# A change to a kernel

A Trainium2 kernel in raw Bass. Each change is traced through the code before it is run; then its result is given, and at the end why.

## The inputs

From the reference program:

~~~python
kernel_name = 'mk_seq_postln_d1_jaxref_r8_5db406'
~~~

The reference program's inputs, by name, type and shape:

~~~text
L0_attn_hidden_states: float32 [1, 2048, 128]
L0_attn_Wq: float32 [128, 256]
L0_attn_Wk: float32 [128, 256]
L0_attn_Wv: float32 [128, 1024]
L0_attn_Wo: float32 [1024, 128]
L0_ffn_P_w: float32 [64, 128]
L0_ffn_U1: float32 [12, 64]
L0_ffn_U2: float32 [12, 64]
L0_ffn_U3: float32 [12, 64]
L0_ffn_W1: float32 [12, 128, 128]
L0_ffn_W2: float32 [12, 128, 128]
L0_ffn_b2: float32 [12, 128]
~~~

## The kernel

This version passes the check below. Parts that the changes do not touch are left out, as marked.

~~~python
from contextlib import ExitStack
import numpy as np
import concourse.bass as bass
from concourse import mybir
F32 = mybir.dt.float32
F32R = mybir.dt.float32r
ALU = mybir.AluOpType
ACT = mybir.ActivationFunctionType
AX_X = mybir.AxisListType.X
AX_XY = mybir.AxisListType.XY
T, D = 2048, 128
NH, DK, DV = 16, 16, 64
P = 128
NCH = T // P
GRP = 512
CPG = GRP // P
NGRP = T // GRP
NA = DK + 1
NF = NA * (NA + 1) // 2
NX = NF - P
KFW = P + 32
ND = NF // NA - 1
DE = DV + 1
VW = DE + 1
HALVES = (slice(0, P // 2), slice(P // 2, P))
NG = 4
HPB = 7
REST0 = 2 * DE + 2
EPS_Z, EPS_LN = 1e-12, 1e-5
NE, NR, TOPK = 12, 3, 3
EU = 4
NU = NE // EU
ZW = NE + 5
SENT = 3.0e38
LAST = NCH - 1
C_FORM, C_COL = 2 * P, 2 * P + KFW
UNITS = ("q0", "q1", "k0", "k1")
def slot_head(s):
    d, p, gg, jj = s // 8, (s % 8) // 4, (s % 4) // 2, s % 2
    return 4 * (2 * d + gg) + 2 * p + jj
def shape_constants():
# ... lines 42 to 65 left out
    sentinels = np.tile(-SENT / 2.0 ** np.arange(5, dtype=np.float32), (P, NR, 1)).astype(np.float32)
    return c, sentinels
def block_kernel(nc, x, xT, wqk, wkv, wo, p_w, uT, w1T, w2T, b2, consts, sents, out):
    with ExitStack() as ctx:
        def sb(name, shape, dt=F32):
            return ctx.enter_context(nc.sbuf_tensor(name, shape, dt))
        def sem(name):
            return ctx.enter_context(nc.semaphore(name))
        s01 = ctx.enter_context(nc.psum_tensor("s01", [P, 2, 512], F32))
        abcd = ctx.enter_context(nc.psum_tensor("abcd", [P, 4, 512], F32))
        ef = ctx.enter_context(nc.psum_tensor("ef", [P, 2, 512], F32))
        bank = [s01[:, 0], s01[:, 1]] + [abcd[:, b] for b in range(4)] + [ef[:, 0], ef[:, 1]]
        A, B, C, DB = bank[2:6]
        EB, FB = bank[6:8]
        x_all = sb("x_all", [P, NCH, D])
        xT_all = sb("xT_all", [D, T])
        wqk_sb = sb("wqk_sb", [D, 4, P])
# ... lines 83 to 88 left out
        cst = sb("cst", [P, C_COL + 10])
        ident, mask = cst[:, 0:P], cst[:, P:2 * P]
        form = cst[:, C_FORM:C_COL]
        main_bias, rest_bias, one_col, eps_col = (cst[:, C_COL + i:C_COL + i + 1] for i in range(4))
        parity = [cst[:, C_COL + 4 + e:C_COL + 5 + e] for e in range(2)]
        block = [cst[:, C_COL + 6 + e:C_COL + 7 + e] for e in range(2)]
        three_col = cst[:, C_COL + 8:C_COL + 9]
        power_col = cst[:, C_COL + 9:C_COL + 10]
        ve, ove = sb("ve", [P, 1]), sb("ove", [P, 1])
        pw_sb = sb("pw_sb", [64, D])
        uT_sb = sb("uT_sb", [64, NR * NE])
        route_w = sb("route_w", [D, NR * NE])
        b2_sb = sb("b2_sb", [NE, D])
        sent_sb = sb("sent_sb", [P, NR, 5])
        x1_all = sb("x1_all", [P, NCH, D])
        x1T = sb("x1T", [D, 2, P])
        z_all = sb("z_all", [P, NCH, NR, ZW])
        zm_all = sb("zm_all", [P, NCH, NR, ZW])
        top_all = sb("top_all", [P, NCH, NR, 8])
        ex = sb("ex", [P, NR, NE])
        chosen = sb("chosen", [P, NR, NE])
        wsum = sb("wsum", [P, NR])
        wr = sb("wr", [P, NR])
        mix_all = sb("mix_all", [P, NCH, NR, NE])
        qk = [sb(f"qk{b}", [P, 6, GRP]) for b in range(2)]
        part_hi, part_lo = (sb(f"qk_{n}", [P, 6, P], F32R) for n in ("hi", "lo"))
# ... lines 115 to 128 left out
        yn = sb("yn", [P, NH, DV])
        yT = sb("yT", [P, NH * DV // P, P])
        stats = sb("stats", [P, 6])
        mv = sb("mv", [P, 2])
        table_probe, table_out = sb("table_probe", [P, 1]), sb("table_out", [P, 2 * NCH + 2])
        rs = sb("rs", [P, 1])
        w1_hi, w1_lo, w2_hi, w2_lo = (sb(n, [D, NE * D], F32R) for n in ("w1_hi", "w1_lo", "w2_hi", "w2_lo"))
        x1_hi, x1_lo = (sb(f"x1T_{n}", [D, P], F32R) for n in ("hi", "lo"))
        prod1, prod2 = (sb(n, [P, NE // 2 + 1, D, 2]) for n in ("prod1", "prod2"))
        steady = prod1[:].rearrange("p a d b -> p (a d b)")[:, 0:GRP]
        hsum, hh = sb("hsum", [P, D]), sb("hh", [P, D])
        hT_hi, hT_lo = sb("hT_hi", [P, P], F32R), sb("hT_lo", [P, P], F32R)
        cT = sb("cT", [NE, P])
        ostats = sb("ostats", [P, 6])
        omv, ors, oshift = sb("omv", [P, 2]), sb("ors", [P, 1]), sb("oshift", [P, 1])
        in_mask = sem("loaded_masks")
        in_qk, in_xT, in_kv, in_cst, in_routers, in_x, in_wo, in_w1, in_w2, in_b2 = (
            sem(f"loaded_{n}") for n in ("wqk_and_first_x", "xT", "wkv", "consts", "routers", "x", "wo", "w1", "w2", "b2"))
        init_v, init_g = sem("init_vector"), sem("init_gpsimd")
        unit_done, qk_ready, qk_ready_v = sem("unit_done"), sem("qk_ready"), sem("qk_ready_vector")
        qf_done, qx_done, s_done, k_done, v_done = (sem(n) for n in ("qf_done", "qx_done", "s_done", "k_done", "v_done"))
        y_done, st_done, dl_done, yt_done, wo_done = (sem(n) for n in ("y_done", "st_done", "dl_done", "yt_done", "wo_done"))
        x1t_done, z_done, rw_done = sem("x1t_done"), sem("z_done"), sem("rw_done")
        qf_ready, qx_ready, sq_ready, v_ready = sem("qf_ready"), sem("qx_ready"), sem("sq_ready"), sem("v_ready")
        st_ready, yt_ready, rs_ready, x1t_ready = sem("st_ready"), sem("yt_ready"), sem("rs_ready"), sem("x1t_ready")
        at_ready, k2_ready, kd_ready, kp_ready = sem("at_ready"), sem("k2_ready"), sem("kd_ready"), sem("kp_ready")
        yn_ready, var_ready, x1_ready = sem("yn_ready"), sem("var_ready"), sem("x1_ready")
        dl_ready, z_ready, x_parts_ready, rw_ready = sem("dl_ready"), sem("z_ready"), sem("x_parts_ready"), sem("rw_ready")
        ks_ready, kc_ready = sem("ksum_ready"), sem("key_const_ready")
        zsaved, wkv_ready, dve_step = sem("z_saved"), sem("wkv_parts_ready"), sem("dve_step")
        tops_ready, shifted, exp_ready = sem("tops_ready"), sem("logits_shifted"), sem("exp_ready")
        marks_ready, picked, sum_ready, mix_ready = (sem(n) for n in ("marks_ready", "picked", "sum_ready", "mix_ready"))
        l1_done, l2_done, turned, b2_done = (sem(n) for n in ("l1_done", "l2_done", "turned", "b2_done"))
        x1_hi_ready, x1_lo_ready = sem("x1T_hi_ready"), sem("x1T_lo_ready")
        w1_hi_ready, w1_lo_ready, w2_hi_ready, w2_lo_ready = (sem(f"{n}_ready") for n in ("w1_hi", "w1_lo", "w2_hi", "w2_lo"))
        prod1_v, prod1_a, hsum_ready, h_ready = (sem(n) for n in ("prod1_vector", "prod1_scalar", "hsum_ready", "h_ready"))
        took, h_lo_ready, b2_ready = sem("took"), sem("hidden_lo_ready"), sem("b2_ready")
        prod2_v, prod2_a, y_ready = (sem(n) for n in ("prod2_vector", "prod2_scalar", "y_ready"))
        ovar_ready, ors_ready, o_ready, out_saved = (sem(n) for n in ("ovar_ready", "ors_ready", "o_ready", "out_saved"))
        pool_step, table_ready = sem("pool_step"), sem("table_ready")
        steady_ready = sem("steady_ready")
        last_mix_turned, last_mix_took, last_o_ready = sem("last_mix_turned"), sem("last_mix_took"), sem("last_o_ready")
        wqk_ready, x_unit_ready = sem("wqk_parts_ready"), sem("x_unit_parts_ready")
        form_ready, parts_ready = sem("form_ready"), sem("qk_parts_ready")
        N_INIT_G = 5
        IN_PARTS = 3
        G_PARTS = 2
        LAG = 1
        FIRST_BANKS = [(C, FB, B)] * (NCH - 2) + [(C, DB, B), (bank[0], bank[1], EB)]
        SECOND_BANKS = [(DB, EB, C)] * (NCH - 2) + [(C, DB, B), (bank[0], DB, B)]
        ORDER, ORDER2 = (2, 0, 1), (2, 1, 0)
        KEY_BANK = [bank[0]] + [A] * (NCH - 1)
        VALUE_BANKS = [(EB, bank[1])] + [(C, B)] * (NCH - 1)
        X1_BANK = [DB] * (NCH - 1) + [A]
        TURN_Y_BANKS = [(A, EB)] * (NCH - 1) + [(A, bank[0])]
        def first_count(c, u):
            return NU * c + ORDER.index(u) + 1
        def second_count(c, u):
            return NU * c + ORDER2.index(u) + 1
        def unit_chunk(U):
            return max(0, U - 6)
        with nc.Block() as block_:
            @block_.sync
            def _(sp):
# ... lines 193 to 200 left out
                sp.dma_start(sent_sb[:], sents).then_inc(in_routers, 16)
                sp.dma_start(b2_sb[:], b2).then_inc(in_b2, 16)
                sp.wait_ge(wkv_ready, 2)
                sp.dma_start(w_raw[:], w1T).then_inc(in_w1, 16)
                sp.dma_start(x_all[:], x.rearrange("(c p) d -> p c d", p=P)).then_inc(in_x, 16)
                sp.dma_start(w2_raw[:], w2T).then_inc(in_w2, 16)
                for c in range(NCH):
                    if c < LAST:
                        sp.wait_ge(o_ready, c + 1)
                    else:
                        sp.wait_ge(last_o_ready, 1)
                    sp.dma_start(out[c * P:(c + 1) * P, :], x1_all[:, c]).then_inc(out_saved, 16)
                sp.wait_ge(out_saved, 16 * NCH)
            @block_.tensor
            def _(pe):
                def keep_steady(dst, columns, rows=steady):
                    nc.tensor.matmul(dst[:, 0:columns], rows[:, 0:P], rows[:, 0:columns], start=True, stop=True)
                def project_unit(U, dst):
                    G, u = U // 4, U % 4
                    if G >= G_PARTS:
                        if U == 4 * G_PARTS:
                            pe.wait_ge(wqk_ready, 2)
                        if u == 0:
                            pe.wait_ge(x_unit_ready, 2 * (G - G_PARTS + 1))
                        in_parts(dst[:], wqk_hi[:, u], wqk_lo[:, u], xu_hi, xu_lo, slice(0, GRP)).then_inc(unit_done, 1)
                        return
                    nc.tensor.matmul(dst[:], wqk_sb[:, u], xT_all[:, G * GRP:(G + 1) * GRP],
                                     start=True, stop=True).then_inc(unit_done, 1)
                def project_first(u, dst):
                    if u == 0:
                        pe.wait_ge(in_qk, 32)
                    nc.tensor.matmul(dst[:, 0:P], wqk_sb[:, u], xT_all[:, 0:P], start=True, stop=True).then_inc(unit_done, 1)
                def project_rest(u, dst):
                    if u == 0:
                        pe.wait_ge(in_xT, 16)
                    nc.tensor.matmul(dst[:, P:GRP], wqk_sb[:, u], xT_all[:, P:GRP], start=True, stop=True).then_inc(unit_done, 1)
                def wait_qk(n):
                    G = n // CPG
                    pe.wait_ge(qk_ready_v, 3 if n else 2)
                    pe.wait_ge(qk_ready, 5 + 4 * G if n else 2)
                def query_features(n):
# ... lines 242 to 256 left out
                    if n >= 2:
                        pe.wait_ge(z_ready, n - 1)
                    if n >= 2:
                        pe.wait_ge(dl_ready, n - 1)
                    b, cols = (n // CPG) % 2, slice((n % CPG) * P, (n % CPG + 1) * P)
                    for i, part in enumerate((part_hi, part_lo) if n >= IN_PARTS else (None,)):
                        for g in range(4):
# ... lines 264 to 267 left out
                            else:
                                mm = nc.tensor.matmul(abcd[:, g, :], form[rows, 0:P], qk[b][rows, 0:4, cols],
                                                      start=True, stop=True, skip_group_check=True)
                    mm.then_inc(qf_done, 1)
                def query_rest(n):
                    pe.wait_ge(qf_ready, 2 * n + 2)
                    b, cols = (n // CPG) % 2, slice((n % CPG) * P, (n % CPG + 1) * P)
                    for j in range(4):
                        for g in range(4):
                            rows = slice(32 * g, 32 * g + 32)
                            mm = nc.tensor.matmul(abcd[32 * j:32 * j + 32, g, 0:P], form[rows, P:KFW], qk[b][rows, j, cols],
                                                  start=True, stop=True, skip_group_check=True)
                    mm.then_inc(qx_done, 1)
                def scores(n):
                    pe.wait_ge(qx_ready, n + 1)
                    b, cols = (n // CPG) % 2, slice((n % CPG) * P, (n % CPG + 1) * P)
                    products = ((part_hi, part_hi), (part_hi, part_lo), (part_lo, part_hi)) if n >= IN_PARTS else ((None, None),)
                    for t in range(2):
                        for i, (kp, qp) in enumerate(products):
                            for g in range(4):
# ... lines 288 to 291 left out
                                else:
                                    mm = nc.tensor.matmul(dst, qk[b][rows, 4 + t, cols], qk[b][rows, 2 * t:2 * t + 2, cols],
                                                          start=True, stop=True, skip_group_check=True)
                    mm.then_inc(s_done, 1)
                def in_parts(dst, xp_hi, xp_lo, w_hi, w_lo, cols):
                    nc.tensor.matmul(dst, xp_hi[:, 0:P], w_hi[:, cols], start=True, stop=False)
                    nc.tensor.matmul(dst, xp_hi[:, 0:P], w_lo[:, cols], start=False, stop=False)
                    return nc.tensor.matmul(dst, xp_lo[:, 0:P], w_hi[:, cols], start=False, stop=True)
                def keys(n):
                    if n:
                        pe.wait_ge(at_ready, 2 * n + 1)
                    pe.wait_ge(x_parts_ready, 2 * n + 2)
                    in_parts(KEY_BANK[n][:, 0:NH * DK], x_hi, x_lo, wkv_hi, wkv_lo, slice(NH * DV, NH * DV + NH * DK)).then_inc(k_done, 1)
                def values(n, u):
                    if u == 0:
                        if n:
                            pe.wait_ge(at_ready, 2 * n + 2)
                        else:
                            pe.wait_ge(wkv_ready, 2)
                        pe.wait_ge(x_parts_ready, 2 * n + 2)
                    in_parts(VALUE_BANKS[n][u][:], x_hi, x_lo, wkv_hi, wkv_lo, slice(u * 512, (u + 1) * 512)).then_inc(v_done, 1)
                def attend(k, d):
                    if d == 0:
# ... lines 315 to 319 left out
                        if k > LAG:
                            pe.wait_ge(prod2_v, 2 * (k - LAG) - 1)
                            pe.wait_ge(b2_ready, k - LAG)
                    else:
                        pe.wait_ge(yn_ready, 2 * k + 1)
# ... lines 325 to 340 left out
                    if k:
# ... lines 342 to 344 left out
                        for g in (2 * d, 2 * d + 1):
                            for p in range(2):
                                c = (g % 2) * 2 * DE
                                mm = nc.tensor.matmul(ef[:, p, c:c + 2 * DE], qx[HALVES[p], g, :],
                                                      sx[HALVES[p], g].rearrange("p a b -> p (a b)"),
                                                      start=False, stop=True, skip_group_check=True)
                    mm.then_inc(y_done, 1)
                def grow_state(k, b, heads=range(HPB)):
                    if b == 0:
# ... lines 354 to 361 left out
                    if heads[-1] == HPB - 1:
                        mm.then_inc(st_done, 1)
                def grow_delta(k):
                    if k < LAST:
# ... lines 366 to 370 left out
                    for g in range(4):
                        for j in range(4):
                            h, c = 4 * g + j, REST0 + g * DE
                            mm = nc.tensor.matmul(DB[32 * j:32 * j + 32, c:c + VW], kf[:, h, P:KFW], v1[:, h, :],
                                                  start=False, stop=True, skip_group_check=True)
                    mm.then_inc(dl_done, 1)
                def turn_y(k, u):
                    pe.wait_ge(yn_ready, 2 * k + u + 1)
                    if u == 0:
                        pe.wait_ge(qf_ready, 2 * min(k + 1, LAST) + 1)
                    if k == 0:
                        pe.wait_ge(in_mask, 16)
                    y2 = yn[:].rearrange("p h e -> p (h e)")
                    for j in range(4):
                        mm = nc.tensor.transpose(TURN_Y_BANKS[k][u][:, j * P:(j + 1) * P], y2[:, (4 * u + j) * P:(4 * u + j + 1) * P], ident)
                    mm.then_inc(yt_done, 1)
                def project_y(k):
                    if k == 0:
                        pe.wait_ge(in_wo, 16)
                    for j in range(NH * DV // P):
                        if j % 4 == 0:
                            pe.wait_ge(yt_ready, 2 * k + j // 4 + 1)
                        mm = nc.tensor.matmul(EB[:, 0:D], yT[:, j, :], wo_sb[:, j, :],
                                              start=(j == 0), stop=(j == NH * DV // P - 1))
                    mm.then_inc(wo_done, 1)
                def turn_x1(k):
                    pe.wait_ge(x1_ready, k + 1)
                    if k < LAST:
                        pe.wait_ge(dl_ready, k + 1)
                    nc.tensor.transpose(X1_BANK[k][:, 0:P], x1_all[:, k], ident).then_inc(x1t_done, 1)
                def route(k):
                    pe.wait_ge(x1t_ready, k + 1)
                    pe.wait_ge(kd_ready, min(k + 2, LAST))
                    nc.tensor.matmul(A[:, P:P + NR * NE], x1T[:, k % 2], route_w[:], start=True, stop=True).then_inc(z_done, 1)
                def first(c, u):
                    pe.wait_ge(x1_hi_ready, c + 1)
                    pe.wait_ge(x1_lo_ready, c + 1)
                    if c == 0:
                        pe.wait_ge(w1_lo_ready, NU)
                    in_parts(FIRST_BANKS[c][u][:], x1_hi, x1_lo, w1_hi, w1_lo, slice(u * EU * D, (u + 1) * EU * D)).then_inc(l1_done, 1)
                def turn(c):
                    pe.wait_ge(h_ready, c + 1)
                    pe.wait_ge(mix_ready, c + 1)
                    nc.tensor.transpose(FB[:, 2 * P:3 * P], hh[:], ident)
                    nc.tensor.transpose(FB[0:NE, 3 * P:4 * P], mix_all[:, c, 2, :], ident).then_inc(turned, 1)
                def turn_last_mix():
                    pe.wait_ge(mix_ready, LAST + 1)
                    pe.wait_ge(b2_ready, LAST)
                    nc.tensor.transpose(FB[0:NE, 3 * P:4 * P], mix_all[:, LAST, 2, :], ident).then_inc(last_mix_turned, 1)
                def turn_last_hidden():
                    pe.wait_ge(h_ready, LAST + 1)
                    pe.wait_ge(b2_ready, LAST + 1)
                    nc.tensor.transpose(FB[:, 2 * P:3 * P], hh[:], ident).then_inc(turned, 1)
                def bias2(c):
                    if c == 0:
                        pe.wait_ge(in_b2, 16)
                    if c < LAST:
                        pe.wait_ge(took, c + 1)
                        pe.wait_ge(h_lo_ready, c + 1)
                    else:
                        pe.wait_ge(last_mix_took, 1)
                    nc.tensor.matmul(FB[:, 0:D], cT[:], b2_sb[:], start=True, stop=True).then_inc(b2_done, 1)
                def second(c, u):
                    pe.wait_ge(h_lo_ready, c + 1)
                    if c == 0:
                        pe.wait_ge(w2_lo_ready, NU)
                    in_parts(SECOND_BANKS[c][u][:], hT_hi, hT_lo, w2_hi, w2_lo, slice(u * EU * D, (u + 1) * EU * D)).then_inc(l2_done, 1)
                def chunk(k):
                    n, c = k + 1, k - LAG
                    if k:
                        route(c)
                    attend(k, 0)
                    if k == 0:
                        for u in range(4):
# ... lines 445 to 459 left out
                    if k == 0:
                        pe.wait_ge(in_routers, 16 * 3)
                        nc.tensor.matmul(FB[:, 0:NR * NE], pw_sb[:], uT_sb[:], start=True, stop=True).then_inc(rw_done, 1)
                    grow_state(k, 0, range(4 if k else 0, HPB))
                    pe.wait_ge(yt_ready, 2 * k + 1)
# ... lines 465 to 522 left out
                first(f, 0)
                pe.wait_ge(z_ready, g)
                turn_y(g, 0)
                attend(g, 1)
# ... lines 527 to 529 left out
                pe.wait_ge(prod1_v, 2 * f + 2)
                turn(f)
                keep_steady(A, 512, xT_all)
                turn_x1(g)
                bias2(f)
                route(g)
                pe.wait_ge(prod1_a, f + 1)
                second(f, 2)
                second(f, 1)
                first(g, 2)
                pe.wait_ge(yt_ready, 2 * g + 2)
                first(g, 0)
                first(g, 1)
                second(f, 0)
                turn_last_mix()
                keep_steady(A, 512, xT_all)
                bias2(g)
                keep_steady(A, 512, xT_all)
                turn_last_hidden()
                keep_steady(A, 512, xT_all)
                pe.wait_ge(prod2_a, f + 2)
                second(g, 2)
                pe.wait_ge(prod2_v, 2 * f + 1)
                second(g, 1)
                pe.wait_ge(prod1_v, 2 * g + 2)
                second(g, 0)
            @block_.scalar
            def _(act):
                def take_unit(U, src):
                    G, u = U // 4, U % 4
                    act.wait_ge(unit_done, U + 5)
                    if G >= 2 and u == 0:
                        act.wait_ge(s_done, CPG * (G - 1))
                    if u >= 2:
                        nc.scalar.activation(qk[G % 2][:, 2 + u, :], src[:], ACT.Copy).then_inc(qk_ready, 1)
                    else:
                        for e in range(2):
                            last = nc.scalar.activation(qk[G % 2][:, 2 * u + e, :], src[:], ACT.Copy, scale=parity[e])
                        last.then_inc(qk_ready, 1)
                def take_first(u):
                    act.wait_ge(unit_done, u + 1)
                    nc.scalar.activation(qk[0][:, 2 + u, 0:P], abcd[:, u, 0:P], ACT.Copy).then_inc(qk_ready, 1)
                def take_rest(u):
                    act.wait_ge(unit_done, 4 + u + 1)
                    if u >= 2:
                        nc.scalar.activation(qk[0][:, 2 + u, P:GRP], abcd[:, u, P:GRP], ACT.Copy).then_inc(qk_ready, 1)
                    else:
                        for e in range(2):
                            last = nc.scalar.activation(qk[0][:, 2 * u + e, P:GRP], abcd[:, u, P:GRP], ACT.Copy, scale=parity[e])
                        last.then_inc(qk_ready, 1)
                def query_squares(n):
                    act.wait_ge(qf_done, n + 1)
                    for p in range(2):
                        nc.scalar.activation(qf[n % 2][:, 8 * p:8 * p + 8, :],
                                             abcd[:, 2 * p:2 * p + 2, :].rearrange("p g (j n) -> p (g j) n", j=4),
                                             ACT.Square, bias=main_bias).then_inc(qf_ready, 1)
                def rest_squares(n):
                    act.wait_ge(qx_done, n + 1)
                    nc.scalar.activation(qx[:], abcd[:, :, 0:P], ACT.Square, bias=rest_bias).then_inc(qx_ready, 1)
                def score_squares(n, p):
                    act.wait_ge(s_done, n + 1)
                    pair = abcd[:, 2 * p:2 * p + 2, :]
                    nc.scalar.activation(pair, pair, ACT.Square, bias=one_col, scale=0.25).then_inc(sq_ready, 1)
                def take_values(n, u):
                    act.wait_ge(v_done, 2 * n + u + 1)
                    nc.scalar.activation(v1[:, 8 * u:8 * u + 8, 0:DV], VALUE_BANKS[n][u][:].rearrange("p (h e) -> p h e", e=DV),
                                         ACT.Copy).then_inc(v_ready, 1)
                def take_state(k, b):
                    act.wait_ge(st_done, 2 * k + b + 1)
                    nc.scalar.activation(st[:, HPB * b:HPB * (b + 1), 0:DE],
                                         s01[:, b, 0:HPB * DE].rearrange("p (h e) -> p h e", e=DE), ACT.Copy).then_inc(st_ready, 1)
                def take_turned_y(k, u):
                    act.wait_ge(yt_done, 2 * k + u + 1)
                    nc.scalar.activation(yT[:, 4 * u:4 * u + 4, :], TURN_Y_BANKS[k][u][:].rearrange("p (j n) -> p j n", j=4),
                                         ACT.Copy).then_inc(yt_ready, 1)
                def take_turned_x1(k):
                    act.wait_ge(x1t_done, k + 1)
                    nc.scalar.activation(x1T[:, k % 2], X1_BANK[k][:, 0:P], ACT.Copy).then_inc(x1t_ready, 1)
                    if k:
                        act.wait_ge(l1_done, NU * k)
                    act.wait_ge(x1t_ready, k + 1)
                    nc.scalar.activation(x1_hi[:], x1T[:, k % 2], ACT.Copy).then_inc(x1_hi_ready, 1)
                def routing_exp(c):
                    act.wait_ge(shifted, c + 1)
                    nc.scalar.activation(ex[:], ex[:], ACT.Exp).then_inc(exp_ready, 1)
                loads = [0]
                def load_table(function):
                    nc.scalar.activation(table_out[:, loads[0]:loads[0] + 1], table_probe[:], function)
                    loads[0] += 1
                def first_products(c):
                    act.wait_ge(mix_ready, c + 1)
                    act.wait_ge(l1_done, first_count(c, 2))
                    if c:
                        act.wait_ge(hsum_ready, c)
                    src = FIRST_BANKS[c][2]
                    for j in range(EU):
                        last = nc.scalar.activation(prod1[:, EU + j // 2, :, j % 2], src[:, j * D:(j + 1) * D], ACT.Copy,
                                                    scale=mix_all[:, c, 0, 2 * EU + j:2 * EU + j + 1])
                    last.then_inc(prod1_a, 1)
                def gelu(c):
                    act.wait_ge(hsum_ready, c + 1)
                    if c:
                        act.wait_ge(turned, c)
                    nc.scalar.activation(hh[:], hsum[:], ACT.Gelu).then_inc(h_ready, 1)
                def take_hidden(c):
                    act.wait_ge(turned, c + 1)
                    if c:
                        act.wait_ge(l2_done, NU * c)
                        act.wait_ge(b2_done, c)
                    last = nc.scalar.activation(hT_hi[:], FB[:, 2 * P:3 * P], ACT.Copy)
                    if c < LAST:
                        last = nc.scalar.activation(cT[:], FB[0:NE, 3 * P:4 * P], ACT.Copy)
                    last.then_inc(took, 1)
                def take_last_mix():
                    act.wait_ge(last_mix_turned, 1)
                    act.wait_ge(b2_done, LAST)
                    nc.scalar.activation(cT[:], FB[0:NE, 3 * P:4 * P], ACT.Copy).then_inc(last_mix_took, 1)
                def second_products(c, u=2):
                    act.wait_ge(l2_done, second_count(c, u))
                    if c:
                        act.wait_ge(y_ready, c if c < LAST else c - 1)
                    src, prod = SECOND_BANKS[c][u], prod2 if c < LAST else prod1
                    for j in range(EU):
                        last = nc.scalar.activation(prod[:, 2 * u + j // 2, :, j % 2], src[:, j * D:(j + 1) * D], ACT.Copy,
                                                    scale=mix_all[:, c, 1, u * EU + j:u * EU + j + 1])
                    last.then_inc(prod2_a, 1)
                def output(c):
                    act.wait_ge(ors_ready, c + 1)
                    nc.scalar.activation(x1_all[:, c], x1_all[:, c], ACT.Identity, bias=oshift[:], scale=ors[:]).then_inc(o_ready, 1)
                def take_keys(n):
                    act.wait_ge(k_done, n + 1)
                    if n:
                        act.wait_ge(kp_ready, 2 * n)
                        act.wait_ge(kd_ready, n)
                    nc.scalar.activation(k2[:].rearrange("p h (c i) -> p h c i", c=2)[:, :, :, 0:DK],
                                         KEY_BANK[n][:, 0:NH * DK].rearrange("p (h i) -> p h i", i=DK).unsqueeze(2).broadcast_to([P, NH, 2, DK]),
                                         ACT.Copy).then_inc(k2_ready, 1)
                def key_constant(n):
                    act.wait_ge(ks_ready, n + 1)
                    if n:
                        act.wait_ge(dl_done, n)
                    nc.scalar.activation(kf[:, :, DK], ksum[:], ACT.Identity, bias=three_col, scale=-1.0).then_inc(kc_ready, 1)
# ... lines 672 to 733 left out
                load_table(ACT.Gelu)
                first_products(f)
                take_turned_y(g, 0)
                take_turned_y(g, 1)
                gelu(f)
                take_hidden(f)
                take_turned_x1(g)
                load_table(ACT.Exp)
                routing_exp(g)
                second_products(f)
                first_products(g)
                second_products(f, 0)
                take_last_mix()
                load_table(ACT.Gelu)
                gelu(g)
                take_hidden(g)
                output(f - 1)
                second_products(g)
                output(f)
            @block_.vector
            def _(dve):
                steps = [0]
                def step(ins):
                    steps[0] += 1
                    ins.then_inc(dve_step, 1)
                    dve.wait_ge(dve_step, steps[0])
                def take_query_unit(u, count, cols):
                    dve.wait_ge(unit_done, count)
                    for e in range(2):
                        last = nc.vector.tensor_scalar(qk[0][:, 2 * u + e, cols], abcd[:, u, cols], parity[e], None, ALU.mult)
                    last.then_inc(qk_ready_v, 1)
                def normalize(k, d):
                    ob = ef[:, :, 0:4 * DE].rearrange("p b (h e) -> p b h e", e=DE)
                    slots = slice(8 * d, 8 * d + 8)
                    dn, rd = (t[:, slots].rearrange("p (b h) -> p b h", b=2) for t in (den, rden))
                    dve.wait_ge(y_done, 2 * k + d + 1)
                    if k:
                        dve.wait_ge(yt_done, 2 * k)
                    step(nc.vector.tensor_scalar(dn, ob[:, :, :, DV], 2 * EPS_Z, None, ALU.add))
                    step(nc.vector.reciprocal(rd, dn))
                    nc.vector.tensor_tensor(yn[:, slots].rearrange("p (b h) e -> p b h e", b=2), ob[:, :, :, 0:DV],
                                            rd.unsqueeze(3).broadcast_to([P, 2, 4, DV]), ALU.mult).then_inc(yn_ready, 1)
                def mask_scores(n, p):
                    heads = slice(8 * p, 8 * p + 8)
                    if n == 0 and p == 0:
                        dve.wait_ge(in_mask, 16)
                    dve.wait_ge(sq_ready, 2 * n + p + 1)
                    nc.vector.scalar_tensor_tensor(out=at[:, heads, :],
                                                   in0=abcd[:, 2 * p:2 * p + 2, :].rearrange("p g (j n) -> p (g j) n", j=4), scalar=1.0,
                                                   in1=mask.unsqueeze(1).broadcast_to([P, 8, P]),
                                                   op0=ALU.add, op1=ALU.mult).then_inc(at_ready, 1)
# ... lines 785 to 797 left out
                def add_delta(k):
                    dve.wait_ge(dl_done, k + 1)
                    nc.vector.tensor_tensor(st[:, 14:16, 0:DE], DB[:, 0:2 * DE].rearrange("p (h e) -> p h e", e=DE),
                                            st[:, 14:16, 0:DE], ALU.add)
                    rest = DB[:, REST0:REST0 + NG * DE].rearrange("p (g e) -> p g e", e=DE)
                    for e in range(2):
                        last = nc.vector.scalar_tensor_tensor(out=sx[:, :, e, :], in0=rest, scalar=block[e], in1=sx[:, :, e, :],
                                                              op0=ALU.mult, op1=ALU.add)
                    last.then_inc(dl_ready, 1)
                def add_residual(k):
                    if k == 0:
                        dve.wait_ge(in_x, 16)
                    dve.wait_ge(wo_done, k + 1)
                    step(nc.vector.tensor_tensor(EB[:, 0:D], EB[:, 0:D], x_all[:, k], ALU.add))
                    step(nc.vector.bn_stats(stats[:], EB[:, 0:D]))
                    nc.vector.bn_aggr(mv[:], stats[:]).then_inc(var_ready, 1)
                def norm(k):
                    dve.wait_ge(rs_ready, k + 1)
                    nc.vector.tensor_scalar(x1_all[:, k], EB[:, 0:D], mv[:, 0:1], rs[:], ALU.subtract, ALU.mult).then_inc(x1_ready, 1)
                def take_routes(k):
                    dve.wait_ge(z_done, k + 1)
                    nc.vector.tensor_copy(z_all[:, k, :, 0:NE], A[:, P:P + NR * NE].rearrange("p (r e) -> p r e", e=NE))\
                      .then_inc(z_ready, 1)
                def find_tops(k):
                    z, top = z_all[:, k], top_all[:, k]
                    dve.wait_ge(z_ready, k + 1)
                    for r in range(NR):
                        mx = nc.vector.max(out=top[:, r, :], in_=z[:, r, 0:NE])
                    mx.then_inc(tops_ready, 1)
                def choose(k):
                    z, zm, top = z_all[:, k], zm_all[:, k], top_all[:, k]
                    dve.wait_ge(tops_ready, k + 1)
                    step(nc.vector.tensor_reduce(out=top[:, :, TOPK:8], in_=sent_sb[:].unsqueeze(3), axis=AX_X, op=ALU.max))
                    for r in range(NR):
                        mr = nc.vector.match_replace(out=zm[:, r, :], in_to_replace=top[:, r, :], in_values=z[:, r, :], imm_value=SENT)
                    mr.then_inc(marks_ready, 1)
                def routing_sum(c):
                    dve.wait_ge(picked, c + 1)
                    step(nc.vector.reduce_sum(wsum[:], ex[:], AX_X))
                    nc.vector.reciprocal(wr[:], wsum[:]).then_inc(sum_ready, 1)
                def scale_unit(prod, u, src, weights):
                    return nc.vector.tensor_tensor(prod[:, 2 * u:2 * u + 2].rearrange("p a d b -> p a b d"),
                                                   src[:].rearrange("p (a b d) -> p a b d", a=2, b=2),
                                                   weights.rearrange("p (a b) -> p a b", b=2).unsqueeze(3).broadcast_to([P, 2, 2, D]),
                                                   ALU.mult)
                def first_mult(c, u):
                    dve.wait_ge(mix_ready, c + 1)
                    dve.wait_ge(l1_done, first_count(c, u))
                    scale_unit(prod1, u, FIRST_BANKS[c][u], mix_all[:, c, 0, EU * u:EU * (u + 1)])\
                      .then_inc(prod1_v, 1)
                def first_sum(c):
                    dve.wait_ge(prod1_v, 2 * c + 2)
                    dve.wait_ge(prod1_a, c + 1)
                    if c:
                        dve.wait_ge(h_ready, c)
                    nc.vector.reduce_sum(hsum[:], prod1[:, 0:NE // 2].rearrange("p a d b -> p d a b"), AX_XY).then_inc(hsum_ready, 1)
                def hidden_low(c):
                    dve.wait_ge(took, c + 1)
                    if c:
                        dve.wait_ge(l2_done, NU * c)
                    nc.vector.tensor_tensor(hT_lo[:], FB[:, 2 * P:3 * P], hT_hi[:], ALU.subtract).then_inc(h_lo_ready, 1)
                def add_bias2(c):
                    dve.wait_ge(b2_done, c + 1)
                    if c and c < LAST:
                        dve.wait_ge(y_ready, c)
                    prod = prod2 if c < LAST else prod1
                    nc.vector.tensor_tensor(prod[:, NE // 2, :, 0], FB[:, 0:D], x1_all[:, c], ALU.add).then_inc(b2_ready, 1)
                def second_mult(c, u):
                    dve.wait_ge(l2_done, second_count(c, u))
                    scale_unit(prod2 if c < LAST else prod1, u, SECOND_BANKS[c][u], mix_all[:, c, 1, EU * u:EU * (u + 1)])\
                      .then_inc(prod2_v, 1)
                def second_sum(c, half=None):
                    cols = slice(0, D) if half is None else slice(half * D // 2, (half + 1) * D // 2)
                    dve.wait_ge(prod2_v, 2 * c + 2 if c < LAST - 1 else 2 * c + 1)
                    dve.wait_ge(prod2_a, c + 1 if c < LAST - 1 else c + 2)
                    dve.wait_ge(b2_ready, c + 1)
                    prod = prod2 if c < LAST else prod1
                    last = nc.vector.reduce_sum(x1_all[:, c, cols], prod[:, :, cols].rearrange("p a d b -> p d a b"), AX_XY)
                    if half != 0:
                        last.then_inc(y_ready, 1)
                def output_stats(c):
                    dve.wait_ge(y_ready, c + 1)
                    step(nc.vector.bn_stats(ostats[:], x1_all[:, c]))
                    if c:
                        dve.wait_ge(ors_ready, c)
                    nc.vector.bn_aggr(omv[:], ostats[:]).then_inc(ovar_ready, 1)
                def last_output():
                    dve.wait_ge(ors_ready, LAST + 1)
                    nc.vector.tensor_scalar(x1_all[:, LAST], x1_all[:, LAST], omv[:, 0:1], ors[:], ALU.subtract, ALU.mult).then_inc(last_o_ready, 1)
                def chunk(k):
                    n, c = k + 1, k - LAG
# ... lines 889 to 902 left out
                    normalize(k, 1)
                    if k == 0:
                        dve.wait_ge(in_routers, 16 * 3)
                        nc.vector.tensor_copy(z_all[:, :, :, NE:ZW],
                                              sent_sb[:].unsqueeze(1).broadcast_to([P, NCH, NR, ZW - NE])).then_inc(init_v, 1)
                        dve.wait_ge(rw_done, 1)
                        nc.vector.tensor_copy(route_w[:], FB[:, 0:NR * NE]).then_inc(rw_ready, 1)
                    if k:
                        first_mult(c, 0)
                    if c >= 1:
                        output_stats(c - 1)
                    if k:
                        first_mult(c, 1)
                        first_sum(c)
                    mask_scores(n, 0)
                    mask_scores(n, 1)
                    if k:
                        hidden_low(c)
                    add_residual(k)
                    if k == 0:
                        key_diagonal(n)
                    add_delta(k)
                    norm(k)
                    if k and n < LAST:
                        key_diagonal(n)
# ... lines 928 to 945 left out
                    chunk(k)
                f, g = LAST - 1, LAST
                take_routes(f)
                find_tops(f)
                normalize(g, 0)
                choose(f)
                routing_sum(f)
                second_sum(f - 1, 0)
                normalize(g, 1)
                first_mult(f, 0)
                first_mult(f, 1)
                first_sum(f)
                add_residual(g)
                second_sum(f - 1, 1)
                norm(g)
                hidden_low(f)
                add_bias2(f)
                take_routes(g)
                find_tops(g)
                choose(g)
                second_mult(f, 1)
                routing_sum(g)
                output_stats(f - 1)
                first_mult(g, 0)
                first_mult(g, 1)
                first_sum(g)
                add_bias2(g)
                second_sum(f, 0)
                hidden_low(g)
                second_sum(f, 1)
                output_stats(f)
                second_mult(g, 1)
                second_mult(g, 0)
                second_sum(g)
                output_stats(g)
                last_output()
            @block_.gpsimd
            def _(pool):
                steps = [0]
                def step(ins):
                    steps[0] += 1
                    ins.then_inc(pool_step, 1)
                    pool.wait_ge(pool_step, steps[0])
                def take_x(n):
                    if n:
                        pool.wait_ge(v_done, 2 * n)
                    cols = slice(n * P, (n + 1) * P)
                    nc.gpsimd.tensor_copy(x_hi[:], xT_all[:, cols]).then_inc(x_parts_ready, 1)
                    pool.wait_ge(x_parts_ready, 2 * n + 1)
                    nc.gpsimd.tensor_tensor(x_lo[:], xT_all[:, cols], x_hi[:], ALU.subtract).then_inc(x_parts_ready, 1)
                def unit_weights():
                    nc.gpsimd.tensor_copy(wqk_hi[:], wqk_sb[:]).then_inc(wqk_ready, 1)
                    pool.wait_ge(wqk_ready, 1)
                    nc.gpsimd.tensor_tensor(wqk_lo[:], wqk_sb[:], wqk_hi[:], ALU.subtract).then_inc(wqk_ready, 1)
                def take_unit_x(G):
                    cols, done = slice(G * GRP, (G + 1) * GRP), 2 * (G - G_PARTS)
                    if G > G_PARTS:
                        pool.wait_ge(unit_done, 4 * G + 4)
                    nc.gpsimd.tensor_copy(xu_hi[:], xT_all[:, cols]).then_inc(x_unit_ready, 1)
                    pool.wait_ge(x_unit_ready, done + 1)
                    nc.gpsimd.tensor_tensor(xu_lo[:], xT_all[:, cols], xu_hi[:], ALU.subtract).then_inc(x_unit_ready, 1)
# ... lines 1007 to 1031 left out
                def deviation(k):
                    pool.wait_ge(var_ready, k + 1)
                    step(nc.gpsimd.tensor_tensor(ve[:], mv[:, 1:2], eps_col, ALU.add))
                    nc.gpsimd.tensor_tensor(rs[:], ve[:], power_col, ALU.pow).then_inc(rs_ready, 1)
                def output_deviation(c):
                    pool.wait_ge(ovar_ready, c + 1)
                    if c:
                        pool.wait_ge(o_ready, c)
                    step(nc.gpsimd.tensor_tensor(ove[:], omv[:, 1:2], eps_col, ALU.add))
                    last = nc.gpsimd.tensor_tensor(ors[:], ove[:], power_col, ALU.pow)
                    if c < LAST:
                        step(last)
                        last = nc.gpsimd.tensor_scalar(oshift[:], omv[:, 0:1], ors[:], -1.0, ALU.mult, ALU.mult)
                    last.then_inc(ors_ready, 1)
                def shift_logits(c):
                    pool.wait_ge(tops_ready, c + 1)
                    top = top_all[:, c, :, 0].unsqueeze(2).broadcast_to([P, NR, NE])
                    nc.gpsimd.tensor_tensor(ex[:], z_all[:, c, :, 0:NE], top, ALU.subtract).then_inc(shifted, 1)
                def routing_picks(c):
                    pool.wait_ge(marks_ready, c + 1)
                    step(nc.gpsimd.tensor_scalar(chosen[:], zm_all[:, c, :, 0:NE], SENT, None, ALU.is_equal))
                    pool.wait_ge(exp_ready, c + 1)
                    nc.gpsimd.tensor_tensor(ex[:], ex[:], chosen[:], ALU.mult).then_inc(picked, 1)
                def routing_mix(c):
                    pool.wait_ge(sum_ready, c + 1)
                    nc.gpsimd.tensor_tensor(mix_all[:, c], ex[:], wr[:].unsqueeze(2).broadcast_to([P, NR, NE]), ALU.mult).then_inc(mix_ready, 1)
                def x1_low(c):
                    pool.wait_ge(x1_hi_ready, c + 1)
                    nc.gpsimd.tensor_tensor(x1_lo[:], x1T[:, c % 2], x1_hi[:], ALU.subtract).then_inc(x1_lo_ready, 1)
                def first_weights(u):
                    if u == ORDER[0]:
                        pool.wait_ge(in_w1, 16)
                    cols = slice(u * EU * D, (u + 1) * EU * D)
                    nc.gpsimd.tensor_copy(w1_hi[:, cols], w_raw[:, cols]).then_inc(w1_hi_ready, 1)
                    pool.wait_ge(w1_hi_ready, ORDER.index(u) + 1)
                    nc.gpsimd.tensor_tensor(w1_lo[:, cols], w_raw[:, cols], w1_hi[:, cols], ALU.subtract).then_inc(w1_lo_ready, 1)
                def second_weights(u):
                    if u == ORDER2[0]:
                        pool.wait_ge(in_w2, 16)
                    cols = slice(u * EU * D, (u + 1) * EU * D)
                    nc.gpsimd.tensor_copy(w2_hi[:, cols], w2_raw[:, cols]).then_inc(w2_hi_ready, 1)
                    pool.wait_ge(w2_hi_ready, ORDER2.index(u) + 1)
                    nc.gpsimd.tensor_tensor(w2_lo[:, cols], w2_raw[:, cols], w2_hi[:, cols], ALU.subtract).then_inc(w2_lo_ready, 1)
# ... lines 1075 to 1124 left out
def kernel(**inputs):
    import concourse.bacc as bacc
    from concourse.bass_utils import run_bass_kernel_spmd
    a = {n.removeprefix("L0_"): np.asarray(v) for n, v in inputs.items()}
    x = np.ascontiguousarray(a["attn_hidden_states"].reshape(T, D))
    consts, sents = shape_constants()
    by_tile = [[(4 * g + 2 * t + e) * DK + i for g in range(4) for e in range(2) for i in range(DK)] for t in range(2)]
    wq, wk = a["attn_Wq"], a["attn_Wk"]
    arrays = {
        "x": x,
        "xT": np.ascontiguousarray(x.T),
        "wqk": np.ascontiguousarray(np.stack([wq[:, by_tile[0]], wq[:, by_tile[1]], wk[:, by_tile[0]], wk[:, by_tile[1]]], axis=1)),
        "wkv": np.concatenate([a["attn_Wv"], wk], axis=1),
        "wo": np.ascontiguousarray(a["attn_Wo"].reshape(NH, DV, D)[[slot_head(s) for s in range(NH)]].reshape(NH * DV, D)),
        "p_w": np.ascontiguousarray(a["ffn_P_w"]),
        "uT": np.ascontiguousarray(np.concatenate([a["ffn_U1"], a["ffn_U2"], a["ffn_U3"]], axis=0).T),
        "w1T": np.ascontiguousarray(a["ffn_W1"].transpose(2, 0, 1).reshape(D, NE * D)),
        "w2T": np.ascontiguousarray(a["ffn_W2"].transpose(2, 0, 1).reshape(D, NE * D)),
        "b2": np.ascontiguousarray(a["ffn_b2"]),
        "consts": consts,
        "sents": sents,
    }
    nc = bacc.Bacc("TRN2", target_bir_lowering=False, num_devices=1)
    handles = [nc.dram_tensor(n, list(v.shape), F32, kind="ExternalInput").ap() for n, v in arrays.items()]
    out = nc.dram_tensor("out", [T, D], F32, kind="ExternalOutput").ap()
    block_kernel(nc, *handles, out)
    r = run_bass_kernel_spmd(nc, [arrays], core_ids=[0])
    return r.results[0]["out"].reshape(1, T, D)
~~~

## The check

Each version is built for the chip and then run in the instruction-level simulator with its race detector on. The run must end, and the outputs must be finite and agree with the reference within bounds. A version can fail by a data race, a semaphore race, a deadlock, NaN or inf, wrong values, a read of memory that it has not written, or a refusal by the build. The simulator fills memory that was never written with NaN and refuses most reads of bytes that still belong to an earlier tile.

## Change 1, to the kernel above

~~~diff
--- before.py
+++ after.py
@@ -98,7 +98,7 @@
         pw_sb = sb("pw_sb", [64, D])
         uT_sb = sb("uT_sb", [64, NR * NE])
         route_w = sb("route_w", [D, NR * NE])
-        b2_sb = sb("b2_sb", [NE, D])
+        b2_sb = sb("b2_sb", [P, D])
         sent_sb = sb("sent_sb", [P, NR, 5])
         x1_all = sb("x1_all", [P, NCH, D])
         x1T = sb("x1T", [D, 2, P])
@@ -138,7 +138,7 @@
         steady = prod1[:].rearrange("p a d b -> p (a d b)")[:, 0:GRP]
         hsum, hh = sb("hsum", [P, D]), sb("hh", [P, D])
         hT_hi, hT_lo = sb("hT_hi", [P, P], F32R), sb("hT_lo", [P, P], F32R)
-        cT = sb("cT", [NE, P])
+        mixT = sb("mixT", [P, 32])
         ostats = sb("ostats", [P, 6])
         omv, ors, oshift = sb("omv", [P, 2]), sb("ors", [P, 1]), sb("oshift", [P, 1])
         in_mask = sem("loaded_masks")
@@ -167,7 +167,7 @@
         ovar_ready, ors_ready, o_ready, out_saved = (sem(n) for n in ("ovar_ready", "ors_ready", "o_ready", "out_saved"))
         pool_step, table_ready = sem("pool_step"), sem("table_ready")
         steady_ready = sem("steady_ready")
-        last_mix_turned, last_mix_took, last_o_ready = sem("last_mix_turned"), sem("last_mix_took"), sem("last_o_ready")
+        mixt_ready, last_o_ready = sem("mix_turned_ready"), sem("last_o_ready")
         wqk_ready, x_unit_ready = sem("wqk_parts_ready"), sem("x_unit_parts_ready")
         form_ready, parts_ready = sem("form_ready"), sem("qk_parts_ready")
         N_INIT_G = 5
@@ -410,16 +410,8 @@
                     in_parts(FIRST_BANKS[c][u][:], x1_hi, x1_lo, w1_hi, w1_lo, slice(u * EU * D, (u + 1) * EU * D)).then_inc(l1_done, 1)
                 def turn(c):
                     pe.wait_ge(h_ready, c + 1)
-                    pe.wait_ge(mix_ready, c + 1)
-                    nc.tensor.transpose(FB[:, 2 * P:3 * P], hh[:], ident)
-                    nc.tensor.transpose(FB[0:NE, 3 * P:4 * P], mix_all[:, c, 2, :], ident).then_inc(turned, 1)
-                def turn_last_mix():
-                    pe.wait_ge(mix_ready, LAST + 1)
-                    pe.wait_ge(b2_ready, LAST)
-                    nc.tensor.transpose(FB[0:NE, 3 * P:4 * P], mix_all[:, LAST, 2, :], ident).then_inc(last_mix_turned, 1)
-                def turn_last_hidden():
-                    pe.wait_ge(h_ready, LAST + 1)
-                    pe.wait_ge(b2_ready, LAST + 1)
+                    if c == LAST:
+                        pe.wait_ge(b2_ready, LAST + 1)
                     nc.tensor.transpose(FB[:, 2 * P:3 * P], hh[:], ident).then_inc(turned, 1)
                 def bias2(c):
                     if c == 0:
@@ -428,8 +420,13 @@
                         pe.wait_ge(took, c + 1)
                         pe.wait_ge(h_lo_ready, c + 1)
                     else:
-                        pe.wait_ge(last_mix_took, 1)
-                    nc.tensor.matmul(FB[:, 0:D], cT[:], b2_sb[:], start=True, stop=True).then_inc(b2_done, 1)
+                        pe.wait_ge(b2_ready, LAST)
+                    pe.wait_ge(mixt_ready, c + 1)
+                    for i in range(4):
+                        rows = slice(32 * i, 32 * i + 32)
+                        mm = nc.tensor.matmul(FB[rows, 0:D], mixT[rows, :], b2_sb[rows, :], start=True, stop=True,
+                                              skip_group_check=True)
+                    mm.then_inc(b2_done, 1)
                 def second(c, u):
                     pe.wait_ge(h_lo_ready, c + 1)
                     if c == 0:
@@ -541,11 +538,10 @@
                 first(g, 0)
                 first(g, 1)
                 second(f, 0)
-                turn_last_mix()
                 keep_steady(A, 512, xT_all)
                 bias2(g)
                 keep_steady(A, 512, xT_all)
-                turn_last_hidden()
+                turn(g)
                 keep_steady(A, 512, xT_all)
                 pe.wait_ge(prod2_a, f + 2)
                 second(g, 2)
@@ -635,15 +631,7 @@
                     act.wait_ge(turned, c + 1)
                     if c:
                         act.wait_ge(l2_done, NU * c)
-                        act.wait_ge(b2_done, c)
-                    last = nc.scalar.activation(hT_hi[:], FB[:, 2 * P:3 * P], ACT.Copy)
-                    if c < LAST:
-                        last = nc.scalar.activation(cT[:], FB[0:NE, 3 * P:4 * P], ACT.Copy)
-                    last.then_inc(took, 1)
-                def take_last_mix():
-                    act.wait_ge(last_mix_turned, 1)
-                    act.wait_ge(b2_done, LAST)
-                    nc.scalar.activation(cT[:], FB[0:NE, 3 * P:4 * P], ACT.Copy).then_inc(last_mix_took, 1)
+                    nc.scalar.activation(hT_hi[:], FB[:, 2 * P:3 * P], ACT.Copy).then_inc(took, 1)
                 def second_products(c, u=2):
                     act.wait_ge(l2_done, second_count(c, u))
                     if c:
@@ -743,7 +731,6 @@
                 second_products(f)
                 first_products(g)
                 second_products(f, 0)
-                take_last_mix()
                 load_table(ACT.Gelu)
                 gelu(g)
                 take_hidden(g)
@@ -856,6 +843,12 @@
                     if c:
                         dve.wait_ge(l2_done, NU * c)
                     nc.vector.tensor_tensor(hT_lo[:], FB[:, 2 * P:3 * P], hT_hi[:], ALU.subtract).then_inc(h_lo_ready, 1)
+                def turn_mix(c):
+                    dve.wait_ge(mix_ready, c + 1)
+                    if c:
+                        dve.wait_ge(b2_done, c)
+                    nc.vector.transpose(mixT[:], mix_all[:, c].rearrange("p r e -> p (r e)")[:, NR * NE - 32:NR * NE])\
+                      .then_inc(mixt_ready, 1)
                 def add_bias2(c):
                     dve.wait_ge(b2_done, c + 1)
                     if c and c < LAST:
@@ -912,6 +905,7 @@
                     if c >= 1:
                         output_stats(c - 1)
                     if k:
+                        turn_mix(c)
                         first_mult(c, 1)
                         first_sum(c)
                     mask_scores(n, 0)
@@ -955,6 +949,7 @@
                 first_mult(f, 0)
                 first_mult(f, 1)
                 first_sum(f)
+                turn_mix(f)
                 add_residual(g)
                 second_sum(f - 1, 1)
                 norm(g)
@@ -967,6 +962,7 @@
                 routing_sum(g)
                 output_stats(f - 1)
                 first_mult(g, 0)
+                turn_mix(g)
                 first_mult(g, 1)
                 first_sum(g)
                 add_bias2(g)
@@ -1140,7 +1136,7 @@
         "uT": np.ascontiguousarray(np.concatenate([a["ffn_U1"], a["ffn_U2"], a["ffn_U3"]], axis=0).T),
         "w1T": np.ascontiguousarray(a["ffn_W1"].transpose(2, 0, 1).reshape(D, NE * D)),
         "w2T": np.ascontiguousarray(a["ffn_W2"].transpose(2, 0, 1).reshape(D, NE * D)),
-        "b2": np.ascontiguousarray(a["ffn_b2"]),
+        "b2": np.tile(np.pad(a["ffn_b2"], ((32 - NE, 0), (0, 0))), (4, 1)),
         "consts": consts,
         "sents": sents,
     }
~~~

### Trace

1. The diff in order.
 - `b2_sb` grows from 12 to 128 partitions, still 128 floats each.
 - `cT` [12, 128] becomes `mixT` [128, 32].
 - `last_mix_turned` and `last_mix_took` go; `mixt_ready` comes.
 - `turn(c)` loses its `mix_ready` wait and the mix transpose; `turn_last_mix` and `turn_last_hidden` go, and `turn` gains a `b2_ready` wait at LAST.
 - `bias2` becomes four 32x32 matmuls into quadrants of `FB[:, 0:D]`, waiting on `mixt_ready`.
 - The PE tail drops `turn_last_mix` and calls `turn(g)`.
 - `take_hidden` loses its `cT` copy and `b2_done` wait; `take_last_mix` goes, with its call.
 - DVE gains `turn_mix`, called in `chunk` after `output_stats(c - 1)`, after `first_sum(f)`, and after `first_mult(g, 0)`.
 - Host `b2` is padded by 20 rows and tiled four times.

2. Values. `mix_all[:, c]` flattens to 36 columns; `[:, NR * NE - 32:NR * NE]` takes columns 4..35. Route 2 occupies 24..35, hence local columns 20..31. Is the vector transpose enough? The Trainium skill's VectorE page says this engine transposes independent 32x32 blocks, so mixT[32i + j, m] = in[32i + m, j]. Matmul i contracts mixT[32i:32i+32, :] with `b2_sb` of the same rows: output row 32i + m is the sum over j of mix[32i + m, j] times b2row[j]. `np.pad(..., ((32 - NE, 0), (0, 0)))` puts zeros in rows 0..19 and b2 in 20..31. The weights 4..23 meet zeros and are finite, because `routing_mix` writes all 36 columns. The sum is exactly the old bias, token for token.

3. Shapes and writers. `b2` is [128, 128] after `np.tile(..., (4, 1))`, and the handle takes `v.shape`, so `sp.dma_start(b2_sb[:], b2)` matches. `in_b2` 16 is still waited at c == 0. `mixT` is fully written by [128, 32]. Per-partition space falls by 96 floats. The transpose has one SBUF input and an SBUF output, both fp32 from partition 0, so neither the quadrant hang nor the two-input rule is touched.

4. Tile legality. For i = 0..3 the operands start at 0, 32, 64, 96 and the output at the same partition, giving row tile 32i and column tile 32i. `query_rest` already uses such starts. Could concurrent row tiles collide in the single bank FB? In `query_rest` each row group g has its own bank `abcd[..., g, ...]`; here four row tiles share a bank, which is new. The PSUM page quotes a vendor guide that different row tiles may not access one bank at once. Its measured collision, however, is for row tiles in one bank and one quadrant, and it describes different quadrants of a bank as independently accessible. Each tile here owns its own quadrant, and each `start=True` clears only that quadrant's bits. The broad wording leaves a residual risk, but no same-quadrant write exists.

5. Completion. Only the last of four matmuls has `.then_inc(b2_done, 1)`. The Trainium skill's TensorE page states that matmuls complete in program order, so `add_bias2` reading all 128 partitions after `b2_done` c + 1 is covered.

6. `mixT` reuse. First trip c = 0: no `b2_done` wait, no earlier reader. Middle c = 5: `b2_done` 5 means bias2(4) finished reading before the overwrite. Last c = 15: `b2_done` 15 is bias2(14). `bias2(c)` waits `mixt_ready` c + 1, and only `turn_mix` increments it, once per c in order 0..15. A later increment cannot satisfy an earlier wait early, because DVE increments in sequence.

7. Does `turn_mix(c)` wait on something DVE supplies later? In chunk k, c = k - 1, it needs bias2(k - 2). `attend` prints `pe.wait_ge(b2_ready, k - LAG)` for k > LAG, so the y that `normalize(k, 1)` already waited for came after add_bias2(k - 2), hence after bias2(k - 2). The same covers `turn_mix(f)`: `normalize(g, 1)` precedes it, and attend(15) waited for `b2_ready` 14, so `b2_done` 14 holds. `mix_ready` is already required by the preceding `first_mult(c, 0)`.

8. `turn_mix(g)` needs `b2_done` 15. PE's bias2(f) needs `took` 15, `h_lo_ready` 15 and `mixt_ready` 15. On DVE, turn_mix(f), norm(g), hidden_low(f) and add_bias2(f) all come before turn_mix(g); add_bias2(f) itself waits for `b2_done` 15. PE needs `x1_ready` 16 for `turn_x1(g)`, and norm(g) is ahead of hidden_low(f) on DVE. No cycle appears.

9. Tail. bias2(g) waits `b2_ready` 15 and `mixt_ready` 16. Before it, PE issues first(g, 2), first(g, 0), first(g, 1) and second(f, 0); `first_mult(g, 0)` waits `l1_done` 47, which first(g, 0) gives as the second unit of ORDER. DVE then runs turn_mix(g), first_mult(g, 1), first_sum(g), add_bias2(g) waiting `b2_done` 16. `turn(g)` waits `h_ready` 16 (gelu after first_sum(g)) and `b2_ready` 16. All reachable.

10. Removed waits. `mix_ready` in `turn`: its mix reader is gone, and `h_ready` c + 1 covers `hh`. `b2_done` in `take_hidden`: it guarded `cT`; `hT_hi` stays guarded by `l2_done`. Can ACT read FB while PE writes it in bias2? bias2(c - 1) precedes turn(c) on PE, and `turned` c + 1 follows it; bias2(c) for c < LAST waits `took` and `h_lo_ready`. For LAST, `b2_ready` 15 follows hidden_low(f), which had waited `took` 15, so every FB reader of f is finished. `turn(g)` then waits for add_bias2(g), and take_hidden(g) for `turned` 16. FIRST_BANKS at c = 14 and 15 omit FB, so first_mult reads elsewhere.

11. Removed names. `cT`, `last_mix_took` and both removed functions appear in no remaining printed line. Parts of `attend` and of the chunk bodies are left out and not judged. `gelu(g)` still waits `turned` 15, given by turn(f).

12. Weighing: values, orders and counts all close. The riskiest new access is the four diagonal tiles in one FB bank, closed by `FB[rows, 0:D]` placing each in its own quadrant; the `mixT` overwrite is closed by `dve.wait_ge(b2_done, c)`. The forecast is a pass, with a bank conflict as the leading alternative.

Verdict before the run: it passes the check (chance of passing: 80 in 100).

### Result

The version failed with a data race.

~~~text
PsumBankConflict: PSUM bank conflict (core 0): PE WRITE(abcd) and the earlier DVE READ(abcd) both use PSUM bank 2, partitions 0-31, and nothing orders them: the earlier instruction is DVE instruction #604 and engine PE is only synchronized with DVE instructions through #602.
Prior Instruction I-6836 : DVE TensorCopy wait:S[z_done]>=16 out=[dt.float32@z_all_set+765:[[816, 128], [17, 3], [1, 12]]] in=[dt.float32@abcd_set+128:[[2048, 128], [1, 36]]]  update:S[z_ready]++1
Current Instruction I-4527 :  PE Matmult out=[dt.float32@abcd_set:[[2048, 128], [1, 512]]] in=[dt.float32@xT_all_set:[[2048, 128], [1, 512]], dt.float32@xT_all_set:[[2048, 128], [1, 128]]] start_tensor_calc=True stop_tensor_calc=True tile_size=(128, 128) tile_position=(0, 0) 
~~~

## Trying a fix

PE writes bank 2, which is A, over all 512 columns from `xT_all`: a `keep_steady(A, 512, xT_all)`. The earlier reader, DVE #604, is `take_routes(g)`, since it waits `z_done` 16 and raises `z_ready`. Before it DVE runs `hidden_low(f)` and `add_bias2(f)`, which fit #602 and #603; PE knows only the first, through `h_lo_ready` 15. The removed `turn_last_mix()` stood between `second(f, 0)` and the filler. Its wait for `mix_ready` 16 came after `take_routes(g)`, through `tops_ready`, and so ordered the filler too. Now the nearest such wait, `mixt_ready` 16, is inside `bias2(g)`, after the filler. PE has to see `z_ready` 16 before it. That wait names the reader directly and leaves the mix transpose off PE; the later two fillers follow it.

~~~diff
--- before.py
+++ after.py
@@ -539,4 +539,5 @@
                 first(g, 1)
                 second(f, 0)
+                pe.wait_ge(z_ready, g + 1)
                 keep_steady(A, 512, xT_all)
                 bias2(g)
~~~

`z_ready` 16 is raised when the read of A completes, so all three late fillers come after it. `take_routes(g)` needs only `route(g)`, `bias2(f)` and earlier PE work, so the wait closes no cycle, and 16 is the last count. `turn_last_mix()` also supplied `b2_ready` 15, which `bias2(g)` still waits for. The remaining risk is a fault hidden behind this one in the final chunk, such as the FB tiles or the result values; the earlier bias products already ran. Chance of passing: 88 in 100.

The patched version passed the check.

The patched version passed, which confirms that the missing `z_ready` 16 was the fault and that no second one showed in the simulator; it was not run on a chip. The patch cures: it gives up only the filler's start before the read of A, since `bias2(g)` already waits for `mixt_ready` 16. The forecast's "needs only" PE work is false: `take_routes(g)` also follows `rs_ready` 16 and `took` 15, neither behind the new wait.

## Why change 1 failed

The deciding rule is the PSUM page's: a TensorE write and a VectorE read of one bank and quadrant must be kept apart, by bank and not by address. Before the change the order came only indirectly, from a wait placed for the mix transpose. A chip could suffer too, with `PSUM_COLLISION` or overwritten routing logits, whenever the read runs late; not run there.

The trace in hindsight. Step 10 went wrong. It is headed "Removed waits" but covers only those of `turn` ("`mix_ready` in `turn`: its mix reader is gone") and `take_hidden`. It never lists `turn_last_mix`'s own `pe.wait_ge(mix_ready, LAST + 1)`, and it treats a wait as mattering only to the operand beside it.

Step 9 then walks the tail from `second(f, 0)` to `bias2(g)` and skips the `keep_steady(A, 512, xT_all)` printed between them, checking reachability rather than bank reuse. Asking what orders that write after `z_ready` 16 would have shown the gap.

Step 12's "orders and counts all close" is false accordingly. Its leading alternative named a bank conflict, but among the four tiles in FB, not in A. The patched version keeps those tiles, so the check accepts them; on a chip they were not run. Step 11 writes "both removed functions", but the diff removes three: `turn_last_mix`, `turn_last_hidden` and `take_last_mix`. The deciding counts of steps 6 to 8 hold.

To carry over. When a removed block holds a semaphore wait, trace what that wait implied for every later instruction on the same engine, especially a filler matmul that overwrites a PSUM bank another engine still reads.
